# A change to a kernel

A Trainium2 kernel in raw Bass. Each change is traced through the code before it is run; then its result is given, and at the end why.

## The inputs

From the reference program:

~~~python
kernel_name = 'mk_early_fusion_embed_d1_tok_img768_r4_804004'
~~~

The reference program's inputs, by name, type and shape:

~~~text
x: float32 [64, 3, 64, 64]
x_txt: int32 [64, 77]
mask_BS_i1_0: int32 [64, 77]
pos_BS: int32 [64, 77]
mask_BS_i0_1: int32 [64, 77]
itok_BS_0_3: int32 [64, 77]
itok_BS_0_9: int32 [64, 77]
L0_tok_W: float32 [192, 768]
L0_tok_b: float32 [192]
L0_txt_W_word: float32 [30522, 192]
L0_txt_W_type: float32 [2, 192]
L0_txt_W_pos: float32 [128, 192]
L0_txt_W_match_ent: float32 [2, 192]
L0_txt_W_sf_ent: float32 [4, 192]
L0_txt_W_match_tok: float32 [2, 192]
L0_txt_W_sf_tok: float32 [4, 192]
L0_txt_W_etype: float32 [10, 192]
L0_txt_W_atype_ent: float32 [2, 192]
L0_txt_W_amatch: float32 [4, 192]
L0_txt_ln_gamma: float32 [192]
L0_txt_ln_beta: float32 [192]
L0_attn_w_qkv: float32 [192, 768]
L0_attn_temp: float32 [12, 1]
L0_attn_w_out: float32 [768, 192]
L0_attn_b_out: float32 [192]
L0_ffn_P: float32 [8, 192, 16]
L0_ffn_C: float32 [8, 64, 16]
L0_ffn_W1: float32 [8, 64, 16, 32]
L0_ffn_b1: float32 [8, 64, 32]
L0_ffn_W2: float32 [8, 64, 32, 16]
L0_ffn_b2: float32 [8, 64, 16]
L0_ffn_G1: float32 [128, 64]
L0_ffn_g1b: float32 [64]
L0_ffn_G2: float32 [64, 192]
L0_ffn_g2b: float32 [192]
~~~

## The kernel

This version passes the check below. Parts that the changes do not touch are left out, as marked.

~~~python
from contextlib import ExitStack
import numpy as np
import concourse.bass as bass
from concourse import mybir
from concourse.alu_op_type import AluOpType as ALU
ACT = mybir.ActivationFunctionType
AX = mybir.AxisListType
F32 = mybir.dt.float32
BF16 = mybir.dt.bfloat16
I32 = mybir.dt.int32
B = 64
NI, NT = 16, 77
N = NI + NT
TOK = B * N
D = 192
D1 = D - 128
KIN = 768
KC = KIN // 128
JJ = 11
TT = 112
SMALL = 26
HEADS, DH = 12, 64
INNER = HEADS * DH
CH = INNER // 128
UB = 4
UT = UB * N
ST = 124
SUB = UT // ST
UNITS = B // UB
S, R, M, H, G = 8, 16, 64, 32, 64
E = S * M
TN = 496
TILES = TOK // TN
TSUB = TN // ST
EB, KH = M // 16, H // 8
PAIRS = S // 2
BLOCKS = 2 * EB
QUADS = BLOCKS * PAIRS
ZP = [0, 0, 0, 1, 1, 2]
WP = [0, 1, 2, 0, 1, 0]
ZROWS = 6 * R + 3
SENTINEL = -3.0e38
LATE = 28200
ARENA = 38300
CHOSEN = 3.0e38
EPS_TXT, EPS_LN = 1e-12, 1e-5
POOL_QUADS = [q for q in range(QUADS) if q % 8 == 4]
DVE_QUADS = QUADS - len(POOL_QUADS)
AHEAD = 4
OUT1_AT, OUT2_AT = 8, (11, 13)
def wait(eng, sem, value):
    if isinstance(value, int) and value <= 0:
        return
    eng.wait_ge(sem, value)
def dve_gated(tile, quad):
    return DVE_QUADS * tile + sum(q not in POOL_QUADS for q in range(quad + 1))
def pool_quads(tile, quad):
    return len(POOL_QUADS) * tile + sum(q <= quad for q in POOL_QUADS)
def build(nc, t):
    with ExitStack() as ctx:
        def sem(name):
            return ctx.enter_context(nc.semaphore(name))
        def sb(name, shape, dt=F32):
            return ctx.enter_context(nc.sbuf_tensor(name, shape, dt))
        h0 = nc.dram_tensor("h0_scratch", (TOK, D), F32, kind="Internal").ap()
        h1d = nc.dram_tensor("h1_scratch", (TOK, D), F32, kind="Internal").ap()
        zq = nc.dram_tensor("z_parts", (3, S * R, TOK), BF16, kind="Internal").ap()
        bq = nc.dram_tensor("bias_codes", (S * R, TOK), F32, kind="Internal").ap()
        gq = nc.dram_tensor("gate_parts", (3, E, TOK), BF16, kind="Internal").ap()
        ident = sb("ident", [128, 128])
        w1s = sb("w1_stack", [ZROWS, E * H], BF16)
        w2p = sb("w2_pad", [128, S * 16, 32])
        b2p = sb("b2_pad", [128, PAIRS, 3, 32], BF16)
        sel = sb("sel", [128, 128], BF16)
        g1w = sb("g1w", [128, G])
        g1b = sb("g1b", [G, 1])
        g2w = sb("g2w", [G + 1, D])
        arena = sb("arena", [128, ARENA])
        class Carver:
            def __init__(self, start=0, end=ARENA):
                self.at, self.end = start, end
            def __call__(self, rows, shape, dt=F32):
                words = int(np.prod(shape)) * (2 if dt == BF16 else 4)
                words = -(-words // 4)
                ap = arena[0:rows, self.at:self.at + words]
                self.at += words
                assert self.at <= self.end, self.at
                if dt != F32:
                    ap = ap.bitcast(dt)
                if len(shape) > 1:
                    names = "abcd"[:len(shape)]
                    ap = ap.rearrange(f"p ({' '.join(names)}) -> p {' '.join(names)}",
                                      **{n: k for n, k in zip(names, shape)})
                return ap
        banks = [ctx.enter_context(nc.psum_tensor(f"bank{i}", [128, 512], F32)) for i in range(2)]
        pair0 = ctx.enter_context(nc.psum_tensor("pair0", [128, 2, 512], F32))
        pair1 = ctx.enter_context(nc.psum_tensor("pair1", [128, 2, 512], F32))
        banks += [ctx.enter_context(nc.psum_tensor(f"bank{i}", [128, 512], F32)) for i in range(6, 8)]
# ... lines 99 to 201 left out
        hid = c3(128, [4, KH, TN])
        gated = c3(128, [2, PAIRS, KH, TN])
        comb = c3(128, [TN])
        gcopy = c3(128, [TN])
# ... lines 206 to 264 left out
        s_gb, s_gat = sem("gates_spread"), sem("hidden_gated")
# ... lines 266 to 268 left out
        def wait_apart(eng, *waits):
            held = [(sm, v if isinstance(v, int) else eng.to_reg(v)) for sm, v in waits]
            if any(not isinstance(v, int) for _, v in held):
                eng.wait_ge(s_const, 1)
            for sm, v in held:
                wait(eng, sm, v)
        gate_banks, code_bank, out_bank = banks[0:2], banks[3], banks[2]
        def gt_bank(s):
            return (banks[0], banks[1], pair1[:, 1])[s]
        def chunk(s, block, k):
            return (s * EB + block) * KH + k
        h0_b = h0.rearrange("(b n) d -> b n d", b=B)
# ... lines 281 to 291 left out
        s_gc, s_pg = sem("gates_copied"), sem("hidden_gated_by_pool")
        def stage1_over(eng):
            eng.wait_ge(s_todma[0], 64 * 6)
            eng.wait_ge(s_todma[1], 64 * 5)
            eng.wait_ge(s_idma[0], 16 * 4)
            eng.wait_ge(s_idma[1], 16 * 4)
            eng.wait_ge(s_ws, 2)
            eng.wait_ge(s_bc, 3)
            eng.wait_ge(s_w2c, 1)
        def has(u):
            return not isinstance(u, int) or 0 <= u < UNITS
        def stage2_over(eng):
            eng.wait_ge(s_stack, 16 * 9)
            wait(eng, s_h1d, 16 * UNITS)
            wait(eng, s_zd, 48 * UNITS)
            wait(eng, s_gd, 48 * UNITS)
            wait(eng, s_bd, 16 * UNITS)
        block = ctx.enter_context(nc.Block())
        @block.sync
        def _(sp):
            sp.dma_start(widx, t["word_ids"]).then_inc(s_ix, 16)
            sp.dma_start(rowidx, t["row_index"]).then_inc(s_tl, 16)
            sp.dma_start(small_ids, t["small_ids"]).then_inc(s_tl, 16)
            sp.dma_start(pos_ids, t["pos_ids"][0:1, :].to_broadcast([128, B * NT])).then_inc(s_tl, 16)
            sp.dma_start(wpos, t["w_pos"]).then_inc(s_tl, 16)
            sp.dma_start(wsmall, t["w_small"]).then_inc(s_tl, 16)
            sp.dma_start(tgam, t["gamma"][0:1, :].to_broadcast([TT, D])).then_inc(s_tl, 16)
            sp.dma_start(tbet, t["beta"][0:1, :].to_broadcast([TT, D])).then_inc(s_tl, 16)
            sp.dma_start(wtok, t["tok_w"].rearrange("(c p) e -> p c e", p=128)).then_inc(s_xt, 16)
            sp.dma_start(tokb, t["tok_b"]).then_inc(s_xt, 16)
# ... lines 322 to 330 left out
            sp.dma_start(wout, t["w_out"].rearrange("(c p) e -> p c e", p=128)).then_inc(s_w2l, 16)
            sp.dma_start(bout, t["b_out"][0:1, :].to_broadcast([ST, D])).then_inc(s_w2l, 16)
            sp.dma_start(pz0, t["pz"][0:128]).then_inc(s_w2l, 16)
            sp.dma_start(pz1, t["pz"][128:D]).then_inc(s_w2l, 16)
# ... lines 335 to 339 left out
            def store_text(jj, par):
                wait_apart(sp, (s_to, jj + 1))
                for bb in range(4):
                    dst = h0_b[16 * bb:16 * bb + 16, bass.ds(NI + 7 * jj, 7), :]
                    sp.dma_start(dst, tout[:, par, bb]).then_inc(s_todma[par], 16)
# ... lines 345 to 351 left out
            def load_x0(u):
                wait_apart(sp, (s_xn["A"], u))
                sp.dma_start(x0, h0_u[u]).then_inc(s_x0, 16)
            def load_xr(u):
                wait_apart(sp, (s_xb, u))
                sp.dma_start(xr, h0_u[u]).then_inc(s_xr, 16)
            def store_h1(u):
                wait_apart(sp, (s_h1, u + 1))
                sp.dma_start(h1_u[u], h1).then_inc(s_h1d, 16)
            def store_codes(u):
                wait_apart(sp, (s_z3, u + 1))
                for p in range(3):
                    sp.dma_start(zq[p, :, bass.ds(u * UT, UT)], zh[:, p]).then_inc(s_zd, 16)
            def store_gates(u):
                wait_apart(sp, (s_g3, SUB * (u + 1)))
                for p in range(3):
                    sp.dma_start(gq_w[p, :, :, bass.ds(u * UT, UT)], gh[:, p]).then_inc(s_gd, 16)
            def store_bias(u):
                wait_apart(sp, (s_bt, u + 1))
                sp.dma_start(bq[:, bass.ds(u * UT, UT)], bt).then_inc(s_bd, 16)
# ... lines 372 to 396 left out
            stage2_over(sp)
            def load_codes(tile, half):
                for i in range(6):
                    sp.dma_start(zst[R * i:R * i + R, half],
                                 zq_r[ZP[i], half, :, :, bass.ds(tile * TN, TN)]).then_inc(s_zl[half], 16)
            def load_gates(tile, q):
                for p in range(3):
                    for a in range(2):
                        for b in range(2):
                            r = 64 * a + 16 * p
                            sp.dma_start(gst[r:r + 16, 2 * q + b],
                                         gq_r[p, a, q // 2, q % 2, b, :, :, bass.ds(tile * TN, TN)]
                                         ).then_inc(s_gl[q], 16)
            def load_bias(tile):
                wait_apart(sp, (s_cb, tile))
                sp.dma_start(bias_t, bq[:, bass.ds(tile * TN, TN)]).then_inc(s_bl, 16)
            def load_h1(tile):
                wait_apart(sp, (s_out, TSUB // 2 * tile))
                sp.dma_start(h1t, h1_t[tile]).then_inc(s_h1l, 16)
            def store_out(tile, par):
                wait_apart(sp, (s_out, TSUB // 2 * (tile + 1)))
                sp.dma_start(out_t[tile], outt[:, par]).then_inc(s_od[par], 16)
# ... lines 419 to 427 left out
            def refill(tile, q):
                wait_apart(sp, (s_gb, QUADS * (tile - 1) + 8 * (q + 1)),
                           (s_hp1, 2 * QUADS * (tile - 1) + 16 * (q + 1)))
                load_gates(tile, q)
                if q % 2 == 1:
                    load_codes(tile, q // 2)
# ... lines 434 to 452 left out
        def _(pool):
            p_ = nc.gpsimd
            p_.iota(iota_i, pattern=[[0, 1]], base=0, channel_multiplier=1).then_inc(s_const, 1)
            p_.memset(ones_row, 1.0)
            p_.memset(mhalf, -0.5).then_inc(s_const, 1)
            def gather(jj, par):
                wait_apart(pool, (s_emb, jj - 1))
                p_.tensor_copy(wnow[:, par], widx[:, bass.ds(4 * jj, 4)]).then_inc(s_wnow, 1)
                wait_apart(pool, (s_wnow, jj + 1))
                for bb in range(4):
                    p_.indirect_dma_start(
                        word[:, par, bb], None, t["w_word"],
                        bass.IndirectOffsetOnAxis(ap=wnow[:, par, bb:bb + 1], axis=0)).then_inc(s_word[par], 16)
            def text_rstd(jj):
                wait_apart(pool, (s_tmv, jj + 1))
                p_.tensor_scalar_add(tve, tmv[:, :, 1], EPS_TXT).then_inc(s_tve, 1)
                pool.wait_ge(s_tve, jj + 1)
                p_.tensor_tensor(trs, tve, mhalf, ALU.pow).then_inc(s_trs, 1)
            pool.wait_ge(s_ix, 16)
            gather(0, 0)
# ... lines 473 to 505 left out
            p_.memset(lsel, 0.0)
            p_.memset(mh2, -0.5).then_inc(s_c2, 1)
            pool.wait_ge(s_c2, 7)
            def rstd(k, u, eps):
                wait_apart(pool, (s_mv[k], u + 1), (s_xn[k], u))
                p_.tensor_scalar_add(ve[k], mv[k][:, :, 1], eps).then_inc(s_ve[k], 1)
                pool.wait_ge(s_ve[k], u + 1)
                p_.tensor_tensor(rs[k], ve[k], mh2, ALU.pow).then_inc(s_rs[k], 1)
            def z_rest(u):
                pool.wait_ge(s_z1, u + 1)
                p_.tensor_tensor(zr, zf, zh[:, 0], ALU.subtract).then_inc(s_zr, 1)
            def z_part3(u):
                pool.wait_ge(s_z2, u + 1)
                p_.tensor_tensor(zh[:, 2], zr, zh[:, 1], ALU.subtract).then_inc(s_z3, 1)
            def shift(u, s):
                pool.wait_ge(s_v8, SUB * u + s + 1)
                wait(pool, s_se, SUB * u)
                p_.tensor_tensor(sd[:, s].rearrange("p (a b) -> p a b", a=S), sc[:, s, :, 0:M],
                                 v8[:, s, :, 0:1].to_broadcast([ST, S, M]), ALU.subtract).then_inc(s_sd, 1)
            def gates(u, s):
                pool.wait_ge(s_gr, SUB * u + s + 1)
                wait(pool, s_gt, SUB * u)
                p_.tensor_tensor(gg[:, s].rearrange("p (a b) -> p a b", a=S),
                                 gu[:, s].rearrange("p (a b) -> p a b", a=S),
                                 gr[:, s].unsqueeze(2).to_broadcast([ST, S, M]), ALU.mult).then_inc(s_gg, 1)
            def gate_part3(u, s):
                pool.wait_ge(s_g2, SUB * u + s + 1)
                p_.tensor_tensor(gh[:, 2, :, ST * s:ST * s + ST], grr[:, s],
                                 gh[:, 1, :, ST * s:ST * s + ST], ALU.subtract).then_inc(s_g3, 1)
            def w2_pi(u, c):
                pool.wait_ge(s_wpi, CH * u + c + 1)
                p_.tensor_tensor(w2pi[:, c], wpi[:, c], wv[:, c], ALU.mult).then_inc(s_w2pi, 1)
            def attended(u, c):
                if c == 0:
                    pool.wait_ge(s_na, u + 1)
                    pool.wait_ge(s_w2pi, CH * (u + 1))
                o = wpi[:, c].rearrange("p (b n) -> p b n", b=UB)
                p_.tensor_tensor(o, o, natt[:, c].unsqueeze(2).to_broadcast([128, UB, N]), ALU.mult).then_inc(s_o, 1)
            def residual_biased(u):
                pool.wait_ge(s_xr, 16 * (u + 1))
                wait(pool, s_h1, u)
                p_.tensor_tensor(xb, xr, bout.unsqueeze(1).to_broadcast([ST, SUB, D]), ALU.add).then_inc(s_xb, 1)
            def pass_pool(i):
                a, b, g = i, i - 1, i - 2
# ... lines 550 to 578 left out
                if has(a + 1):
                    rstd("A", a + 1, EPS_LN)
                if has(g):
                    gate_part3(g, 0)
                    gate_part3(g, 1)
            pool.wait_ge(s_w2l, 16 * (6 + UB + S))
            rstd("A", 0, EPS_LN)
            for i in range(4):
                pass_pool(i)
            with pool.Fori(4, UNITS - 1) as i:
                pass_pool(i)
            for i in range(UNITS - 1, UNITS + 2):
                pass_pool(i)
            gate_part3(UNITS - 1, 2)
            stage2_over(pool)
            p_.memset(zst[96:ZROWS], 1.0).then_inc(s_ones, 1)
            pool.wait_ge(s_ones, 1)
            p_.memset(y1[G:G + 1], 1.0).then_inc(s_ones, 1)
            def gate_quad(tile, quad):
                block, j = divmod(quad, PAIRS)
                wait(pool, s_code, QUADS * tile + PAIRS * (block - 1))
                pool.wait_ge(s_gc, pool_quads(tile, quad))
                pool.wait_ge(s_hid, 2 * QUADS * tile + 2 * quad + 2)
                for half in range(2):
                    pair = slice(2 * half, 2 * half + 2)
                    p_.tensor_tensor(gated[:, block % 2, j, pair], hid[:, quad % 4, pair],
                                     gcopy.unsqueeze(1).to_broadcast([128, 2, TN]), ALU.mult).then_inc(s_pg, 1)
            def add_bias(tile):
                wait_apart(pool, (s_comb, tile + 1), (s_bl, 16 * (tile + 1)))
                p_.tensor_tensor(code, comb, bias_t, ALU.add).then_inc(s_cb, 1)
            def tile_pool(tile, first):
                for quad in POOL_QUADS:
                    gate_quad(tile, quad)
                    if quad == POOL_QUADS[0] and not first:
                        add_bias(tile - 1)
            tile_pool(0, True)
            with pool.Fori(1, TILES) as tile:
                tile_pool(tile, False)
            add_bias(TILES - 1)
        @block.scalar
        def _(act):
            a_ = nc.scalar
            def image(k):
                act.wait_ge(s_ips, k + 1)
                wait(act, s_idma[k % 2], 16 * (k // 2))
                a_.copy(img[:, k % 2], banks[k % 2][:, 0:D]).then_inc(s_iev, 1)
                act.wait_ge(s_iev, k + 1)
                act.dma_start(h0_b[8 * k:8 * k + 8, 0:NI, :], img[:, k % 2]).then_inc(s_idma[k % 2], 16)
            def mean_off(jj):
                act.wait_ge(s_tneg, jj + 1)
                wait(act, s_tmul, jj - 1)
                for bb in range(4):
                    last = a_.activation(tnorm[:, jj % 2, bb], emb[:, jj % 2, D * bb:D * bb + D], ACT.Identity,
                                         bias=tneg[:, bb:bb + 1])
                last.then_inc(s_xm, 1)
            def b2_part(part, src):
                wait(act, s_br, part)
                for o in range(2):
                    rows = slice(64 * o, 64 * o + 64)
                    last = a_.copy(b2p[rows, :, part, 16 * o:16 * o + 16], src[rows])
                last.then_inc(s_bc, 1)
# ... lines 640 to 669 left out
            def xT(k, u):
                act.wait_ge(s_tp[k], u + 1)
                a_.copy(xt0[k], banks[0][:, 0:UT])
                a_.copy(xt1[k], banks[1][0:D1, 0:UT]).then_inc(s_xt_[k], 1)
            def w_copy(u, c):
                act.wait_ge(s_wp, CH * u + c + 1)
                wait(act, s_w2pi, CH * (u - 1) + c + 1)
                src = pair0[:, c % 2, 0:UT]
                a_.copy(wv[:, c], src).then_inc(s_wv, 1)
                for b in range(UB):
                    last = a_.activation(wsq[:, c, N * b:N * b + N], src[:, N * b:N * b + N], ACT.Square,
                                         accum_out=n2[:, c, b:b + 1])
                last.then_inc(s_wsq, 1)
            def copy_bias(u):
                act.wait_ge(s_bp, u + 1)
                wait(act, s_bd, 16 * u)
                a_.copy(bt, pair1[:, 0, 0:UT]).then_inc(s_bt, 1)
            def z_copies(u):
                act.wait_ge(s_z, u + 1)
                wait(act, s_zd, 48 * u)
                wait(act, s_z3, u)
                a_.copy(zf, pair1[:, 1, 0:UT]).then_inc(s_zf, 1)
                a_.copy(zh[:, 0], pair1[:, 1, 0:UT]).then_inc(s_z1, 1)
            def z_part2(u):
                act.wait_ge(s_zr, u + 1)
                a_.copy(zh[:, 1], zr).then_inc(s_z2, 1)
            def scores_copy(u, s):
                act.wait_ge(s_sp, SUB * u + s + 1)
                wait(act, s_mr, SUB * u)
                wait(act, s_sd, SUB * u)
                a_.copy(sc[:, s, :, 0:M], banks[2][0:ST, :].rearrange("p (a b) -> p a b", a=S)).then_inc(s_sc, 1)
            def logits_exp(u):
                act.wait_ge(s_lm, u + 1)
                a_.activation(pe_, lg, ACT.Exp, bias=nmax, accum_out=psm).then_inc(s_pe, 1)
            def scores_exp(u, s):
                act.wait_ge(s_sd, SUB * u + s + 1)
                wait(act, s_gu, SUB * u)
                a_.activation(se[:, s], sd[:, s], ACT.Exp).then_inc(s_se, 1)
            def gate_part1(u, s):
                act.wait_ge(s_gt, SUB * u + s + 1)
                if s == 0:
                    wait(act, s_gd, 48 * u)
                    wait(act, s_bp, u)
                a_.copy(gh[:, 0, :, ST * s:ST * s + ST],
                        gt_bank(s)[:, 0:4 * ST].rearrange("p (a b) -> p a b", a=4)).then_inc(s_g1, 1)
            def gate_part2(u, s):
                act.wait_ge(s_grr, SUB * u + s + 1)
                a_.copy(gh[:, 1, :, ST * s:ST * s + ST], grr[:, s]).then_inc(s_g2, 1)
# ... lines 718 to 746 left out
                    gate_part2(g, 0)
                    gate_part1(g, 1)
                    gate_part2(g, 1)
                    gate_part1(g, 2)
            for i in range(4):
                if i == 2:
                    act.wait_ge(s_stack, 16 * 9)
                pass_act(i)
            with act.Fori(4, UNITS) as i:
                pass_act(i)
            for i in range(UNITS, UNITS + 2):
                pass_act(i)
            gate_part2(UNITS - 1, 2)
            copy_bias(UNITS - 1)
            stage2_over(act)
            act.wait_ge(s_ones, 2)
            act.wait_ge(s_w, 64)
            def gelu(tile, pair):
                quad = pair // 2
                act.wait_ge(s_hp1, 2 * QUADS * tile + pair + 1)
                before = (tile, quad - 4) if quad >= 4 else (tile - 1, quad - 4 + QUADS)
                if before[1] in POOL_QUADS:
                    wait(act, s_pg, 2 * pool_quads(*before) - 1 + pair % 2)
                elif pair % 2 == 0:
                    wait(act, s_gat, dve_gated(*before))
                a_.activation(hid[:, quad % 4, 2 * (pair % 2):2 * (pair % 2) + 2], (pair0, pair1)[pair % 2][:, :, 0:TN],
                              ACT.Gelu_apprx_tanh).then_inc(s_hid, 1)
            def copy_gates(tile, quad):
                act.wait_ge(s_gb, QUADS * tile + quad + 1)
                wait(act, s_pg, 2 * pool_quads(tile, quad) - 2)
                a_.copy(gcopy, gate_banks[quad % 2][:, 0:TN]).then_inc(s_gc, 1)
            def copy_code(tile):
                act.wait_ge(s_code, QUADS * (tile + 1))
                a_.copy(comb, code_bank[:, 0:TN]).then_inc(s_comb, 1)
            def gelu_out(tile):
                act.wait_ge(s_f1, tile + 1)
                a_.activation(y1[0:G], out_bank[0:G, 0:TN], ACT.Gelu_apprx_tanh,
                              bias=g1b[:]).then_inc(s_y1, 1)
            def tile_act(tile, first):
                for pair in range(2 * QUADS):
                    gelu(tile, pair)
                    if pair % 2 == 1 and pair // 2 in POOL_QUADS:
                        copy_gates(tile, pair // 2)
                    if not first:
                        if pair == 9:
                            copy_code(tile - 1)
                        if pair == 2 * OUT1_AT + 5:
                            gelu_out(tile - 1)
            tile_act(0, True)
            with act.Fori(1, TILES) as tile:
                tile_act(tile, False)
            copy_code(TILES - 1)
            gelu_out(TILES - 1)
        @block.vector
        def _(dve):
            v_ = nc.vector
            v_.memset(ident[:], 0.0)
            v_.memset(sel[:], 0.0)
            v_.memset(tempc, 0.0)
            v_.memset(cbd, 0.0)
            v_.memset(maskh, 1.0)
            v_.memset(headsel, 0.0)
            v_.memset(b2p[:], 0.0)
# ... lines 810 to 815 left out
            def onehots(jj, par):
                wait(dve, s_tps, jj - 1)
                v_.tensor_scalar(ohp[:, par].rearrange("p a b -> p (a b)"), pos_ids[:, bass.ds(jj * 448, 448)],
                                 iota_f, None, ALU.is_equal)
                v_.tensor_scalar(ohs[:, par].rearrange("p a b -> p (a b)"), small_ids[:, bass.ds(jj * 448, 448)],
                                 rowidx, None, ALU.is_equal).then_inc(s_oh, 1)
            def scaled(jj, par):
                dve.wait_ge(s_xm, jj + 1)
                dve.wait_ge(s_trs, jj + 1)
                for bb in range(4):
                    last = v_.scalar_tensor_tensor(out=tmul[:, bb], in0=tnorm[:, par, bb], scalar=trs[:, bb:bb + 1],
                                                   in1=tgam, op0=ALU.mult, op1=ALU.mult)
                last.then_inc(s_tmul, 1)
            def shifted(jj, par):
                dve.wait_ge(s_tmul, jj + 1)
                wait(dve, s_todma[par], use_count(jj, par))
                v_.tensor_tensor(tout[:, par], tmul, tbet.unsqueeze(1).to_broadcast([TT, 4, D]),
                                 ALU.add).then_inc(s_to, 1)
            def use_count(jj, par):
                if isinstance(jj, int):
                    return 64 * (jj // 2)
                return 32 * (jj - par)
            def text_step(jj, par):
# ... lines 839 to 861 left out
                dve.wait_ge(s_tmv, jj + 1)
                v_.tensor_scalar(tneg, tmv[:, :, 0], -1.0, None, ALU.mult).then_inc(s_tneg, 1)
            onehots(0, 0)
            for jj in range(3):
# ... lines 866 to 869 left out
            def b2_rest(part, src):
                dve.wait_ge(s_bc, part + 1)
                for o in range(2):
                    rows = slice(64 * o, 64 * o + 64)
                    last = v_.tensor_tensor(b2r[rows], src[rows], b2p[rows, :, part, 16 * o:16 * o + 16],
                                            ALU.subtract)
                last.then_inc(s_br, 1)
# ... lines 877 to 895 left out
            def bn_stats(k, u, src):
                for s in range(SUB):
                    last = v_.bn_stats(st[k][:, s], src[:, s])
                last.then_inc(s_st[k], 1)
            def bn_aggr(k, u):
                wait_apart(dve, (s_st[k], u + 1))
                for s in range(SUB):
                    last = v_.bn_aggr(mv[k][:, s], st[k][:, s])
                last.then_inc(s_mv[k], 1)
            def norm(k, u, src, s):
                if s == 0:
                    dve.wait_ge(s_rs[k], u + 1)
                    wait(dve, s_tp[k], u)
                one = v_.tensor_scalar(xn[k][:, s], src[:, s], mv[k][:, s, 0:1], rs[k][:, s:s + 1],
                                       ALU.subtract, ALU.mult)
                if s == SUB - 1:
                    one.then_inc(s_xn[k], 1)
            def top8(u, s):
                n = SUB * u + s
                wait_apart(dve, (s_sc, n + 1), (s_sd, SUB * u))
                for g in range(S):
                    last = v_.max(v8[:, s, g], sc[:, s, g, 0:M])
                last.then_inc(s_v8, 1)
            def top4(u, s):
                dve.wait_ge(s_v8, SUB * u + s + 1)
                v_.tensor_copy(v4[:, s, :, 0:4], v8[:, s, :, 0:4]).then_inc(s_v4, 1)
            def mark(u, s):
                wait_apart(dve, (s_v4, SUB * u + s + 1))
                for g in range(S):
                    last = v_.match_replace(mr[:, s, g], v4[:, s, g], sc[:, s, g], CHOSEN)
                last.then_inc(s_mr, 1)
            def raw(u, s):
                n = SUB * u + s
                dve.wait_ge(s_se, n + 1)
                dve.wait_ge(s_mr, n + 1)
                wait(dve, s_gg, SUB * u)
                v_.scalar_tensor_tensor(out=gu[:, s].rearrange("p (a b) -> p a b", a=S), in0=mr[:, s, :, 0:M],
                                        scalar=CHOSEN, in1=se[:, s].rearrange("p (a b) -> p a b", a=S),
                                        op0=ALU.is_equal, op1=ALU.mult).then_inc(s_gu, 1)
            def raw_sum(u, s):
                dve.wait_ge(s_gu, SUB * u + s + 1)
                v_.tensor_reduce(gs[:, s], gu[:, s].rearrange("p (a b) -> p a b", a=S), AX.X, ALU.add).then_inc(s_gs, 1)
            def raw_recip(u, s):
                dve.wait_ge(s_gs, SUB * u + s + 1)
                v_.reciprocal(gr[:, s], gs[:, s]).then_inc(s_gr, 1)
            def rest(u, s):
                n = SUB * u + s
                dve.wait_ge(s_g1, n + 1)
                wait(dve, s_g3, SUB * u)
                v_.tensor_tensor(grr[:, s], gt_bank(s)[:, 0:4 * ST].rearrange("p (a b) -> p a b", a=4),
                                 gh[:, 0, :, ST * s:ST * s + ST], ALU.subtract).then_inc(s_grr, 1)
            def pi_recip(u):
                dve.wait_ge(s_pe, u + 1)
                v_.reciprocal(prc, psm).then_inc(s_pr, 1)
            def pi_made(u):
                dve.wait_ge(s_pr, u + 1)
                v_.tensor_scalar(pi[:, 0:N], pe_, prc, None, ALU.mult).then_inc(s_pi, 1)
            def pi_sum(u):
                dve.wait_ge(s_pi, u + 1)
                v_.tensor_reduce(pss, pi[:, 0:N], AX.X, ALU.add).then_inc(s_ps, 1)
            def pi_sum_eps(u):
                dve.wait_ge(s_ps, u + 1)
                v_.tensor_scalar(pse, pss, 1e-8, None, ALU.add).then_inc(s_pse, 1)
            def pi_complete(u):
                dve.wait_ge(s_pse, u + 1)
                v_.reciprocal(pi[:, N:N + 1], pse).then_inc(s_pix, 1)
            def w_pi(u, c):
                dve.wait_ge(s_pb, CH * u + c + 1)
                pb = pair0[:, c % 2, 0:UB * (N + 1)].rearrange("p (b n) -> p b n", b=UB)
                v_.tensor_tensor(wpi[:, c].rearrange("p (b n) -> p b n", b=UB),
                                 wv[:, c].rearrange("p (b n) -> p b n", b=UB), pb[:, :, 0:N],
                                 ALU.mult).then_inc(s_wpi, 1)
                v_.tensor_copy(rsc[:, c], pb[:, :, N]).then_inc(s_rsc, 1)
            def attn_dots(u, c):
                dve.wait_ge(s_w2pi, CH * u + c + 1)
                v_.tensor_reduce(dots[:, c], w2pi[:, c].rearrange("p (b n) -> p b n", b=UB), AX.X,
                                 ALU.add).then_inc(s_dt, 1)
            def neg_attn(u):
                dve.wait_ge(s_dt, CH * (u + 1))
                dve.wait_ge(s_rsc, CH * (u + 1))
                v_.tensor_tensor(dsc, dots, rsc, ALU.mult).then_inc(s_ds, 1)
                dve.wait_ge(s_ds, u + 1)
                v_.tensor_scalar(dmi, dsc, -1.0, -1.0, ALU.mult, ALU.add).then_inc(s_dm, 1)
                dve.wait_ge(s_dm, u + 1)
                v_.reciprocal(natt, dmi).then_inc(s_na, 1)
            def norms_floored(u):
                dve.wait_ge(s_wsq, CH * (u + 1))
                v_.tensor_scalar(n2m, n2, 1e-24, None, ALU.max).then_inc(s_nm, 1)
            def norms_inverted(u):
                dve.wait_ge(s_nm, u + 1)
                v_.reciprocal(inv, n2m).then_inc(s_inv, 1)
            def head_weights(u):
                dve.wait_ge(s_inv, u + 1)
                for b in range(UB):
                    last = v_.tensor_tensor(lsel[:, b, :, 0:HEADS], maskh,
                                            inv[:, :, b:b + 1].to_broadcast([128, CH, HEADS]), ALU.mult)
                last.then_inc(s_L, 1)
            def logits_max(u):
                dve.wait_ge(s_lg, u + 1)
                v_.tensor_scalar(lg, pair1[:, 0, 0:N], tempc, None, ALU.mult).then_inc(s_lt, 1)
                dve.wait_ge(s_lt, u + 1)
                v_.tensor_reduce(nmax, lg, AX.X, ALU.max, negate=True).then_inc(s_lm, 1)
            def residual(u, half):
                if half == 0:
                    dve.wait_ge(s_hp, u + 1)
                    dve.wait_ge(s_xb, u + 1)
                    wait(dve, s_h1d, 16 * u)
                    v_.tensor_tensor(h1[:, 0:2], banks[3][0:ST, 0:2 * D].rearrange("p (a b) -> p a b", a=2),
                                     xb[:, 0:2], ALU.add)
                else:
                    v_.tensor_tensor(h1[:, 2], banks[2][0:ST, 0:D], xb[:, 2], ALU.add).then_inc(s_h1, 1)
# ... lines 1007 to 1081 left out
                    residual(b, 1)
                if has(b):
                    dve.wait_ge(s_h1, b + 1)
                    bn_stats("G", b, h1)
            dve.wait_ge(s_x0, 16)
            bn_stats("A", 0, x0)
            bn_aggr("A", 0)
            for s in range(SUB):
                norm("A", 0, x0, s)
            for i in range(4):
                pass_dve(i)
            with dve.Fori(4, UNITS - 1) as i:
                pass_dve(i)
            for i in range(UNITS - 1, UNITS + 2):
                pass_dve(i)
            rest(UNITS - 1, 2)
            stage2_over(dve)
            def gate_quad(tile, quad):
                dve.wait_ge(s_hid, 2 * QUADS * tile + 2 * quad + 2)
                dve.wait_ge(s_gb, QUADS * tile + quad + 1)
                block, j = divmod(quad, PAIRS)
                if j == 0 or quad - 1 in POOL_QUADS:
                    wait(dve, s_code, QUADS * tile + PAIRS * (block - 1))
                v_.tensor_tensor(gated[:, block % 2, j], hid[:, quad % 4],
                                 gate_banks[quad % 2][:, 0:TN].unsqueeze(1).to_broadcast([128, KH, TN]),
                                 ALU.mult).then_inc(s_gat, 1)
            def add_out(tile, half, par):
                dve.wait_ge(s_f2, 2 * tile + half + 1)
                if half == 0:
                    dve.wait_ge(s_h1l, 16 * (tile + 1))
                    if isinstance(tile, int):
                        dve.wait_ge(s_od[par], 16 * (tile // 2 + 1))
                    else:
                        wait(dve, s_od[par], 8 * (tile - par) + 16)
                v_.tensor_tensor(outt[:, par, 2 * half:2 * half + 2],
                                 out_bank[0:ST, 0:2 * D].rearrange("p (a b) -> p a b", a=2),
                                 h1t[:, 2 * half:2 * half + 2], ALU.add).then_inc(s_out, 1)
            def tile_dve(tile, par, first):
                for quad in range(QUADS):
                    if quad not in POOL_QUADS:
                        gate_quad(tile, quad)
                    if not first:
                        for half in range(2):
                            if quad == OUT2_AT[half] + 1:
                                add_out(tile - 1, half, 1 - par)
            tile_dve(0, 0, True)
            with dve.Fori(0, (TILES - 2) // 2) as i:
                for k in range(2):
                    tile_dve(2 * i + 1 + k, 1 - k, False)
            tile_dve(TILES - 1, 1, False)
            add_out(TILES - 1, 0, 1)
            add_out(TILES - 1, 1, 1)
        @block.tensor
        def _(pe):
            t_ = nc.tensor
            def image(k):
                wait(pe, s_iev, k - 1)
                for c in range(KC):
                    t_.matmul(banks[k % 2][:, 0:D], xt[:, c, 128 * k:128 * k + 128], wtok[:, c],
                              start=(c == 0), stop=False)
                t_.matmul(banks[k % 2][:, 0:D], ones_row, tokb, start=False, stop=True).then_inc(s_ips, 1)
            def tables(jj, par):
                pe.wait_ge(s_oh, jj + 1)
                wait(pe, s_emb, jj - 1)
                for bb in range(4):
                    o = (pair0, pair1)[par][0:TT, bb // 2, D * (bb % 2):D * (bb % 2) + D]
                    t_.matmul(o, ohp[:, par, bb], wpos, start=True, stop=False)
                    last = t_.matmul(o, ohs[:, par, bb], wsmall, start=False, stop=True)
                last.then_inc(s_tps, 1)
# ... lines 1151 to 1167 left out
            def transposes(k, u, other_done):
                pe.wait_ge(s_xn[k], u + 1)
                wait(pe, *other_done)
                for s in range(SUB):
                    t_.transpose(banks[0][:, ST * s:ST * s + ST], xn[k][:, s, 0:128], ident[0:ST, 0:ST])
                    last = t_.transpose(banks[1][0:D1, ST * s:ST * s + ST], xn[k][:, s, 128:D],
                                        ident[0:ST, 0:ST])
                last.then_inc(s_tp[k], 1)
            def w_product(u, c):
                if c == 0:
                    pe.wait_ge(s_xt_["A"], u + 1)
                if c < 2:
                    wait(pe, s_rsc, CH * (u - 1) + 5 + c)
                else:
                    wait(pe, s_wsq, CH * u + c - 1)
                o = pair0[:, c % 2, 0:UT]
                t_.matmul(o, wq0[:, 128 * c:128 * c + 128], xt0["A"], start=True, stop=False)
                t_.matmul(o, wq1[:, 128 * c:128 * c + 128], xt1["A"], start=False, stop=True).then_inc(s_wp, 1)
            def bias(u):
                pe.wait_ge(s_g3, SUB * (u + 1))
                wait(pe, s_lt, u + 3 if has(u + 2) else UNITS)
                for i in range(6):
                    for j in range(PAIRS):
                        mm = t_.matmul(pair1[32 * j:32 * j + 32, 0, 0:UT], b2p[:, j, WP[i]], gh[:, ZP[i], j],
                                       start=(i == 0), stop=(i == 5), skip_group_check=True)
                mm.then_inc(s_bp, 1)
            def z_product(u):
                pe.wait_ge(s_xt_["G"], u + 1)
                wait(pe, s_grr, SUB * u)
                t_.matmul(pair1[:, 1, 0:UT], pz0, xt0["G"], start=True, stop=False)
                t_.matmul(pair1[:, 1, 0:UT], pz1, xt1["G"], start=False, stop=True).then_inc(s_z, 1)
            def scores(u, s):
                if s == 0:
                    pe.wait_ge(s_zf, u + 1)
                    pe.wait_ge(s_h1, u + 1)
                wait(pe, s_sc, SUB * u + s)
                t_.matmul(banks[2][0:ST, :], zf[:, ST * s:ST * s + ST], cbd, start=True, stop=True).then_inc(s_sp, 1)
            def logits(u):
                pe.wait_ge(s_L, u + 1)
                wait(pe, s_bt, u - 2)
                for b in range(UB):
                    for c in range(CH):
                        last = t_.matmul(pair1[32 * b:32 * b + 32, 0, 0:N], lsel[:, b, c],
                                         wsq[:, c, N * b:N * b + N], start=(c == 0), stop=(c == CH - 1))
                last.then_inc(s_lg, 1)
            def spread_pi(u, c):
                pe.wait_ge(s_pix, u + 1)
                if c < 2:
                    pe.wait_ge(s_wsq, CH * u + 5 + c)
                else:
                    wait(pe, s_rsc, CH * u + c - 1)
                for b in range(UB):
                    last = t_.matmul(pair0[:, c % 2, (N + 1) * b:(N + 1) * (b + 1)], headsel[:, b, c],
                                     pi, start=True, stop=True)
                last.then_inc(s_pb, 1)
            def gates_transposed(u, s):
                pe.wait_ge(s_z1, u + 1)
                pe.wait_ge(s_gg, SUB * u + s + 1)
                for q in range(4):
                    last = t_.transpose(gt_bank(s)[:, ST * q:ST * q + ST], gg[:, s, 128 * q:128 * q + 128],
                                        ident[0:ST, 0:ST])
                last.then_inc(s_gt, 1)
            def out_product(u, s):
                if s == 0:
                    pe.wait_ge(s_o, CH * (u + 1))
                    wait(pe, s_h1, u)
                if s == 2:
                    wait(pe, s_sc, SUB * u)
                o = banks[3][0:ST, D * s:D * s + D] if s < 2 else banks[2][0:ST, 0:D]
                for c in range(CH):
                    last = t_.matmul(o, wpi[:, c, ST * s:ST * s + ST], wout[:, c], start=(c == 0), stop=(c == CH - 1))
                if s == 2:
                    last.then_inc(s_hp, 1)
            def pass_pe(i):
# ... lines 1242 to 1258 left out
                for c in range(CH):
                    if has(a):
                        w_product(a, c)
                    if has(g) and c < SUB:
                        scores(g, c)
                if has(g - 1):
# ... lines 1265 to 1283 left out
            for i in range(UNITS, UNITS + 2):
                pass_pe(i)
            bias(UNITS - 1)
            stage2_over(pe)
            pe.wait_ge(s_ones, 2)
            pe.wait_ge(s_w, 64)
            def hidden(tile, pair):
                block, j = divmod(pair // 2, PAIRS)
                o, eb = divmod(block, EB)
                if pair % QUADS == 0:
                    pe.wait_ge(s_zl[o], 96 * (tile + 1))
                wait(pe, s_hid, 2 * QUADS * tile + pair - 1)
                for a in range(2):
                    x = chunk(2 * j + o, eb, 2 * (pair % 2) + a) * 128
                    mm = t_.matmul((pair0, pair1)[pair % 2][:, a, 0:TN], w1s[:, x:x + 128], zst[:, o, j],
                                   start=True, stop=True)
                mm.then_inc(s_hp1, 1)
            def spread(tile, quad):
                block, j = divmod(quad, PAIRS)
                if quad % (QUADS // 4) == 0:
                    pe.wait_ge(s_gl[block // 2], 192 * (tile + 1))
                before = (tile, quad - 2) if quad >= 2 else (tile - 1, quad - 2 + QUADS)
                if before[1] in POOL_QUADS:
                    pe.wait_ge(s_gc, pool_quads(*before))
                else:
                    wait(pe, s_gat, dve_gated(*before))
                rows = slice(64 * (j % 2), 64 * (j % 2) + 48)
                t_.matmul(gate_banks[quad % 2][:, 0:TN], sel[rows], gst[rows, block, j // 2],
                          start=True, stop=True).then_inc(s_gb, 1)
            def decode(tile, block, k):
                if k == 0:
                    pe.wait_ge(s_gat, dve_gated(tile, PAIRS * block + PAIRS - 1))
                    wait(pe, s_pg, 2 * pool_quads(tile, PAIRS * block + PAIRS - 1))
                    if block == 0:
                        wait(pe, s_comb, tile)
                o, eb = divmod(block, EB)
                for j in range(PAIRS):
                    mm = t_.matmul(code_bank[32 * j:32 * j + 32, 0:TN], w2p[:, chunk(2 * j + o, eb, k)],
                                   gated[:, block % 2, j, k], start=(block == 0 and k == 0),
                                   stop=(block == BLOCKS - 1 and k == KH - 1), skip_group_check=True)
                mm.then_inc(s_code, 1)
            def out1(tile):
                pe.wait_ge(s_cb, tile + 1)
                pe.wait_ge(s_h1l, 16 * (tile + 1))
                t_.matmul(out_bank[0:G, 0:TN], g1w[:], code, start=True, stop=True).then_inc(s_f1, 1)
            def out2(tile, half):
                pe.wait_ge(s_y1, tile + 1)
                if half == 1:
                    pe.wait_ge(s_out, 2 * tile + 1)
                for k in range(2):
                    x = ST * (2 * half + k)
                    mm = t_.matmul(out_bank[0:ST, D * k:D * k + D], y1[:, x:x + ST], g2w[:],
                                   start=True, stop=True)
                mm.then_inc(s_f2, 1)
            def tile_pe(tile, first, last):
                def spread_next(quad):
                    if quad + 1 < QUADS:
                        spread(tile, quad + 1)
                    elif not last:
                        spread(tile + 1, 0)
                def hidden_ahead(quad, ahead):
                    pair = 2 * quad + ahead
                    if pair < 2 * QUADS:
                        hidden(tile, pair)
                    elif not last:
                        hidden(tile + 1, pair - 2 * QUADS)
                def decode_next(quad):
                    block, k = divmod(quad - PAIRS, KH)
                    if block >= 0:
                        decode(tile, block, k)
                    elif not first:
                        decode(tile - 1, BLOCKS - 1, k)
                for quad in range(QUADS):
                    spread_next(quad)
                    hidden_ahead(quad, AHEAD)
                    decode_next(quad)
                    hidden_ahead(quad, AHEAD + 1)
                    if not first:
                        if quad == OUT1_AT:
                            out1(tile - 1)
                        for half in range(2):
                            if quad == OUT2_AT[half]:
                                out2(tile - 1, half)
# ... lines 1367 to 1378 left out
def kernel(**inputs):
# ... lines 1380 to 1382 left out
    def ids(x):
        return x.reshape(4, 16, 11, 7).transpose(2, 0, 1, 3)
# ... lines 1385 to 1420 left out
    for name, v in arrays.items():
        v = np.ascontiguousarray(v)
        feed["in_" + name] = v
        t[name] = nc.dram_tensor("in_" + name, v.shape, mybir.dt.from_np(v.dtype), kind="ExternalInput").ap()
    t["out"] = nc.dram_tensor("out_h", (B, N, D), F32, kind="ExternalOutput").ap()
# ... lines 1426 to 1429 left out
~~~

## The check

Each version is built for the chip and then run in the instruction-level simulator with its race detector on. The run must end, and the outputs must be finite and agree with the reference within bounds. A version can fail by a data race, a semaphore race, a deadlock, NaN or inf, wrong values, a read of memory that it has not written, or a refusal by the build. The simulator fills memory that was never written with NaN and refuses most reads of bytes that still belong to an earlier tile. The race detector takes semaphore waits and drains, with what follows from them, as order. Queue order serves between TensorE's matmuls and transposes, except in the row-tile case below; on another engine it does not order a compute instruction's write after an earlier compute instruction's read, whatever the distance. It also counts as data races, when nothing orders them, two engines on one PSUM bank and 32-partition quadrant, reads included; two matmuls from different row tiles of one tiling mode into one bank and quadrant; and two Pool instructions in which different Q7 cores both read or both write the same 16 partitions, the cores being counted from each operand's start partition. A wait on an engine's compute instruction covers its earlier compute instructions. Most reads of SBUF or PSUM bytes last written under another tensor's name are refused, padding included.

## Change 1, to the kernel above

~~~diff
--- before.py
+++ after.py
@@ -44,18 +44,15 @@
 ARENA = 38300
 CHOSEN = 3.0e38
 EPS_TXT, EPS_LN = 1e-12, 1e-5
-POOL_QUADS = [q for q in range(QUADS) if q % 8 == 4]
-DVE_QUADS = QUADS - len(POOL_QUADS)
+SHARED = [q for q in range(QUADS) if q % 4 == 1]
 AHEAD = 4
 OUT1_AT, OUT2_AT = 8, (11, 13)
 def wait(eng, sem, value):
     if isinstance(value, int) and value <= 0:
         return
     eng.wait_ge(sem, value)
-def dve_gated(tile, quad):
-    return DVE_QUADS * tile + sum(q not in POOL_QUADS for q in range(quad + 1))
-def pool_quads(tile, quad):
-    return len(POOL_QUADS) * tile + sum(q <= quad for q in POOL_QUADS)
+def shared(tile, quad):
+    return len(SHARED) * tile + sum(q <= quad for q in SHARED)
 def build(nc, t):
     with ExitStack() as ctx:
         def sem(name):
@@ -597,19 +594,17 @@
             def gate_quad(tile, quad):
                 block, j = divmod(quad, PAIRS)
                 wait(pool, s_code, QUADS * tile + PAIRS * (block - 1))
-                pool.wait_ge(s_gc, pool_quads(tile, quad))
+                pool.wait_ge(s_gc, shared(tile, quad))
                 pool.wait_ge(s_hid, 2 * QUADS * tile + 2 * quad + 2)
-                for half in range(2):
-                    pair = slice(2 * half, 2 * half + 2)
-                    p_.tensor_tensor(gated[:, block % 2, j, pair], hid[:, quad % 4, pair],
-                                     gcopy.unsqueeze(1).to_broadcast([128, 2, TN]), ALU.mult).then_inc(s_pg, 1)
+                p_.tensor_tensor(gated[:, block % 2, j, 2:4], hid[:, quad % 4, 2:4],
+                                 gcopy.unsqueeze(1).to_broadcast([128, 2, TN]), ALU.mult).then_inc(s_pg, 1)
             def add_bias(tile):
                 wait_apart(pool, (s_comb, tile + 1), (s_bl, 16 * (tile + 1)))
                 p_.tensor_tensor(code, comb, bias_t, ALU.add).then_inc(s_cb, 1)
             def tile_pool(tile, first):
-                for quad in POOL_QUADS:
+                for quad in SHARED:
                     gate_quad(tile, quad)
-                    if quad == POOL_QUADS[0] and not first:
+                    if quad == SHARED[1] and not first:
                         add_bias(tile - 1)
             tile_pool(0, True)
             with pool.Fori(1, TILES) as tile:
@@ -765,15 +760,15 @@
                 quad = pair // 2
                 act.wait_ge(s_hp1, 2 * QUADS * tile + pair + 1)
                 before = (tile, quad - 4) if quad >= 4 else (tile - 1, quad - 4 + QUADS)
-                if before[1] in POOL_QUADS:
-                    wait(act, s_pg, 2 * pool_quads(*before) - 1 + pair % 2)
+                if pair % 2 == 1 and before[1] in SHARED:
+                    wait(act, s_pg, shared(*before))
                 elif pair % 2 == 0:
-                    wait(act, s_gat, dve_gated(*before))
+                    wait(act, s_gat, QUADS * before[0] + before[1] + 1)
                 a_.activation(hid[:, quad % 4, 2 * (pair % 2):2 * (pair % 2) + 2], (pair0, pair1)[pair % 2][:, :, 0:TN],
                               ACT.Gelu_apprx_tanh).then_inc(s_hid, 1)
             def copy_gates(tile, quad):
                 act.wait_ge(s_gb, QUADS * tile + quad + 1)
-                wait(act, s_pg, 2 * pool_quads(tile, quad) - 2)
+                wait(act, s_pg, shared(tile, quad) - 1)
                 a_.copy(gcopy, gate_banks[quad % 2][:, 0:TN]).then_inc(s_gc, 1)
             def copy_code(tile):
                 act.wait_ge(s_code, QUADS * (tile + 1))
@@ -785,7 +780,7 @@
             def tile_act(tile, first):
                 for pair in range(2 * QUADS):
                     gelu(tile, pair)
-                    if pair % 2 == 1 and pair // 2 in POOL_QUADS:
+                    if pair % 2 == 1 and pair // 2 in SHARED:
                         copy_gates(tile, pair // 2)
                     if not first:
                         if pair == 9:
@@ -1100,10 +1095,11 @@
                 dve.wait_ge(s_hid, 2 * QUADS * tile + 2 * quad + 2)
                 dve.wait_ge(s_gb, QUADS * tile + quad + 1)
                 block, j = divmod(quad, PAIRS)
-                if j == 0 or quad - 1 in POOL_QUADS:
+                if j == 0:
                     wait(dve, s_code, QUADS * tile + PAIRS * (block - 1))
-                v_.tensor_tensor(gated[:, block % 2, j], hid[:, quad % 4],
-                                 gate_banks[quad % 2][:, 0:TN].unsqueeze(1).to_broadcast([128, KH, TN]),
+                n = KH // 2 if quad in SHARED else KH
+                v_.tensor_tensor(gated[:, block % 2, j, 0:n], hid[:, quad % 4, 0:n],
+                                 gate_banks[quad % 2][:, 0:TN].unsqueeze(1).to_broadcast([128, n, TN]),
                                  ALU.mult).then_inc(s_gat, 1)
             def add_out(tile, half, par):
                 dve.wait_ge(s_f2, 2 * tile + half + 1)
@@ -1118,8 +1114,7 @@
                                  h1t[:, 2 * half:2 * half + 2], ALU.add).then_inc(s_out, 1)
             def tile_dve(tile, par, first):
                 for quad in range(QUADS):
-                    if quad not in POOL_QUADS:
-                        gate_quad(tile, quad)
+                    gate_quad(tile, quad)
                     if not first:
                         for half in range(2):
                             if quad == OUT2_AT[half] + 1:
@@ -1302,20 +1297,20 @@
                 block, j = divmod(quad, PAIRS)
                 if quad % (QUADS // 4) == 0:
                     pe.wait_ge(s_gl[block // 2], 192 * (tile + 1))
+                wait(pe, s_gat, QUADS * tile + quad - 1)
                 before = (tile, quad - 2) if quad >= 2 else (tile - 1, quad - 2 + QUADS)
-                if before[1] in POOL_QUADS:
-                    pe.wait_ge(s_gc, pool_quads(*before))
-                else:
-                    wait(pe, s_gat, dve_gated(*before))
+                if before[1] in SHARED:
+                    wait(pe, s_gc, shared(*before))
                 rows = slice(64 * (j % 2), 64 * (j % 2) + 48)
                 t_.matmul(gate_banks[quad % 2][:, 0:TN], sel[rows], gst[rows, block, j // 2],
                           start=True, stop=True).then_inc(s_gb, 1)
             def decode(tile, block, k):
                 if k == 0:
-                    pe.wait_ge(s_gat, dve_gated(tile, PAIRS * block + PAIRS - 1))
-                    wait(pe, s_pg, 2 * pool_quads(tile, PAIRS * block + PAIRS - 1))
+                    pe.wait_ge(s_gat, QUADS * tile + PAIRS * (block + 1))
                     if block == 0:
                         wait(pe, s_comb, tile)
+                if k == KH // 2:
+                    pe.wait_ge(s_pg, shared(tile, PAIRS * (block + 1) - 1))
                 o, eb = divmod(block, EB)
                 for j in range(PAIRS):
                     mm = t_.matmul(code_bank[32 * j:32 * j + 32, 0:TN], w2p[:, chunk(2 * j + o, eb, k)],
~~~

### Trace

**Step 1. The diff, in order.**
- Constants: `POOL_QUADS` (4, 12, 20, 28) becomes `SHARED`, q % 4 == 1: 1, 5, 9, ..., 29, eight per tile. `dve_gated` and `pool_quads` go; `shared(tile, quad)` arrives.
- Pool `gate_quad`: one product over slices 2:4 of `hid` into `gated`; one `s_pg` increment per shared quad instead of two.
- Pool `tile_pool`: `add_bias` moves to after quad 5.
- ACT `gelu`: waits on `s_pg` for odd pairs of shared quads, on `s_gat` for all even pairs.
- ACT `copy_gates`: `s_pg` value `shared - 1`; runs for the shared quads.
- DVE `gate_quad`: runs for every quad, over 0:2 in a shared one and 0:4 otherwise; `s_code` wait only at j == 0.
- PE `spread`: `s_gat` wait always, `s_gc` wait also where quad - 2 is shared.
- PE `decode`: `s_gat` at k == 0, `s_pg` at k == 2.

Sizes: QUADS = 32, PAIRS = 4, KH = 4, BLOCKS = 8, TILES = 12, TN = 496. No buffer grows.

**Step 2. Pool product: is its input complete and its output free?**
Quad 1, tile 0: `s_gc >= 1`, `s_hid >= 4`, and the `s_code` value is -4, skipped. `s_hid` 4 means pairs 0..3, so both halves of `hid[:, 1]` are written. Quad 9 (block 2): `s_code >= 4`, which is the end of decode block 0, the previous reader of `gated[:, 0]`. Quad 1 of tile 1: `s_code >= 28`, blocks 0..6 of tile 0, and block 6 is the last reader of slot 0. The operands are in SBUF and each has 2 x 496 elements per partition. It closes on `pool.wait_ge(s_hid, ...)` and the `s_code` wait.

**Step 3. Can `gcopy` be overwritten while Pool reads it?**
`copy_gates(0, 5)` waits `s_pg >= 2 - 1 = 1`, so Pool's quad 1 has finished. Tile 1, quad 1: `8 + 1 - 1 = 8`, all eight of tile 0. It closes on `wait(act, s_pg, shared(tile, quad) - 1)`.

**Step 4. Can `gelu` overwrite `hid` too early?**
Pair 10 (quad 5, even) writes slot 1, slices 0:2, and waits `s_gat >= 2`: DVE has finished quad 1. Pair 11 writes 2:4 and waits `s_pg >= 1`: Pool has finished quad 1. For quad 4, pair 8 waits `s_gat >= 1`, and pair 9 follows on the same engine behind that wait, with only DVE reading slot 0. In tile 0, quads 0..3, the values are at most 0 and are skipped. In tile 1, pair 3 waits `s_pg >= shared(0, 29) = 8`. Closed.

**Step 5. Does PE overwrite a gate bank before its readers finish?**
`spread(0, 3)` writes `banks[1]`, last filled by quad 1. It waits `s_gat >= 2` and, with 1 in `SHARED`, `s_gc >= 1`. Both readers are covered. `spread(1, 1)` waits `s_gat >= 32`; quad 31 is not shared. `spread(0, 4)` waits `s_gat >= 3`, covering quad 2. The write side closes.

**Step 6. Are the two readers of one gate bank kept apart from each other?**
Until this change a Pool quad's bank was read by ACT alone, because `if quad not in POOL_QUADS` kept DVE away. Now `tile_dve` calls `gate_quad` for every quad. For quad 1 of tile 0, `gate_banks[1]` is `banks[1]`, all 128 partitions.

DVE reads `gate_banks[quad % 2][:, 0:TN]` after `s_hid >= 4`, `s_gb >= 2` and, at j == 0 of an earlier quad, `s_code`. ACT reads the same `gate_banks[quad % 2][:, 0:TN]` in `copy_gates(0, 1)` after `s_gb >= 2`; its `s_pg` value is 0.

Does DVE's wait follow ACT's copy? `s_hid` reaches 4 by the Gelu of pair 3, and `copy_gates` is issued after that Gelu. So `s_hid >= 4` covers the Gelu and not the copy. DVE's `gate_quad` has no wait on `s_gc`.

Does ACT's copy wait for DVE? It waits on `s_gb` and `s_pg`. The latest `s_gat` value ACT has awaited by then is for quad - 4: nothing in tile 0 for quad 1, and quad 1 when quad 5 is copied. `s_pg` comes from Pool, whose product waits on `s_gc`, `s_hid` and `s_code`, none of which covers DVE's product of the current quad.

So no path exists in either direction. The Gelu's completion releases both: ACT's next instruction is the copy, and DVE starts its product. The Trainium skill's PSUM page states that two engines on one bank and quadrant at once raise `PSUM_COLLISION`, reads against reads included, and names ScalarE-read with VectorE-read as measured. The check likewise counts reads. The suspicion stands: an unordered ACT/DVE pair on `banks[1]`, at all eight shared quads of every tile.

**Step 7. Does some other line order them?**
`spread(0, 3)` waits for both readers, but that lies after both. `decode(0, 0, 0)` waits for `s_gat` and also lies after. Quads 0 and 2 use `banks[0]`. Nothing closes step 6.

**Step 8. Decode's inputs.**
k = 0, 1 read slices 0 and 1, written by DVE in every quad: `s_gat >= 32 * tile + 4 * (block + 1)`. k = 2, 3 read 2:4, and block 0 waits `s_pg >= shared(0, 3) = 1`. The last block waits `shared(tile, 31) = 8 * tile + 8`. Closed.

**Step 9. DVE's fewer `s_code` waits.**
DVE now gates j = 0 in every block, so the wait at j == 0 precedes the other three quads on the same queue. Closed.

**Step 10. Can the moved `add_bias` block the loop?**
In tile 1, `add_bias(0)` needs `s_comb >= 1`, copied after pair 9, which needs `s_code >= 32`, the decode issued at PE quad 3. That decode needs `s_pg >= 8`, all of tile 0. Pool's quad 5 needs pair 11, whose `hidden` is issued at PE quad 3. `out1` waits for `s_cb` at PE quad 8, later than all of these. No cycle. The PE tail (1367 to 1378) is left out, and nothing rests on it.

**Step 11. Weighing.**
The counters, the slot reuse and the progress all hold. The one fault is the pair of reads of `banks[1]` by ACT's `copy_gates` and DVE's `gate_quad`, released by the same Gelu and unordered on every schedule; it is met first at quad 1 of tile 0. The forecast is a data race of the PSUM bank kind.

Verdict before the run: it fails with a data race (chance of passing: 4 in 100).

### Result

The version failed with a data race.

~~~text
PsumBankConflict: PSUM bank conflict (core 0): DVE READ(bank1) and the earlier Activation READ(bank1) both use PSUM bank 1, partitions 0-31, and nothing orders them: the earlier instruction is Activation instruction #895 and engine DVE is only synchronized with Activation instructions through #894.
Prior Instruction I-2561 : ACT TensorCopy wait:S[gates_spread]>=2 out=[dt.float32@arena_set+30256:[[38300, 128], [1, 496]]] in=[dt.float32@bank1_set:[[512, 128], [1, 496]]]  update:S[gates_copied]++1
Current Instruction I-4626 : DVE TensorTensor wait:S[gates_spread]>=2 out=[dt.float32@arena_set+15872:[[38300, 128], [1, 992]]] in=[dt.float32@arena_set+7936:[[38300, 128], [1, 992]], dt.float32@bank1_set:[[512, 128], [0, 2], [1, 496]]] op=AluOpType.mult  update:S[hidden_gated]++1
~~~

## Trying a fix

Step 6 found this fault. ACT's `I-2561` is `copy_gates` and DVE's `I-4626` is `gate_quad`, both on bank1 after `gates_spread>=2`, at quad 1 of tile 0. DVE is synchronized through #894, one short of the copy, #895. A repair has to make DVE wait on `s_gc` in shared quads.

~~~diff
--- before.py
+++ after.py
@@ -1099,4 +1099,6 @@
                     wait(dve, s_code, QUADS * tile + PAIRS * (block - 1))
                 n = KH // 2 if quad in SHARED else KH
+                if quad in SHARED:
+                    dve.wait_ge(s_gc, shared(tile, quad))
                 v_.tensor_tensor(gated[:, block % 2, j, 0:n], hid[:, quad % 4, 0:n],
                                  gate_banks[quad % 2][:, 0:TN].unsqueeze(1).to_broadcast([128, n, TN]),
~~~

`s_gc >= shared(tile, quad)` counts the copy of that very quad, so DVE reads after ACT at all eight shared quads. The new risk is a cycle: the copy needs its own quad's spread and Gelu, and Pool's product four quads back, which needs only older decodes. None of these needs DVE's current product. `spread` already keeps the next writer of `banks[1]` behind both readers. What is left is a fault that the first one hid, perhaps in the left-out tail. Chance of passing: 90 in 100.

The patched version passed the check.

The run confirms that the `s_gc` wait cures the fault and that no cycle or second fault shows in the check; the patched version was not run on a chip. The forecast's "which needs only older decodes" is false: Pool's `gate_quad` also waits on `s_gc` and `s_hid`. Its "has to" is too narrow: an `s_gat` wait in `copy_gates` for the current quad would order the same two reads in the other direction; that was not run. The patch gives up the overlap of the two reads and keeps the split. In `spread` the `s_gc` wait is now redundant, since `s_gat` covers it.

## Why change 1 failed

The passing kernel gave each quad's bank one reader: ACT for Pool quads, DVE for the others.

The deciding rule is in the check and in the Trainium skill's PSUM page: two engines must not access one bank and quadrant at once, reads included. The page reports wrong read data and status 1004 for overlapping ScalarE and VectorE reads, so on a chip reads that overlap can return wrong data.

The trace in hindsight. Step 6 decided it, and step 7 rightly found nothing that closes it. Recounts agree: eight shared quads per tile, `spread(0, 3)` at `s_gat >= 2`, quad 1 of tile 1 at `s_code >= 28`, and `shared(0, 31)` = 8. Steps 2 to 5 and 8 to 10 are supported by the patched version, which keeps all their counters and adds one wait on DVE. Step 10's "nothing rests on it" is false: in the printed lines `tile_pe` begins at quad 1 for `spread` and at pair 4 for `hidden`, so `spread(0, 0)`, pairs 0 to 3 of tile 0, and the last tile's final decode, `out1` and `out2` must be issued in lines 1367 to 1378. The counts of tile 0 and the end of the run rest on them; the patched version leaves those lines as they were and passes.

To carry over. When a change lets a second engine read a PSUM bank and 32-partition quadrant that another engine also reads, look for an order between the two reads, in either direction and through any chain of waits; waiting for the writer, or for both before the next write, does not keep their reads apart.
